# New token-to-partition layout (four consecutive tokens per partition), with the matching rank count, column reordering, projection slices and engine split

A Trainium2 kernel in raw Bass, reviewed for correctness before it was run.

## The reference

~~~python
import numpy as np
import jax
import jax.numpy as jnp
def _softmax(x, axis=-1):
    return jax.nn.softmax(x, axis=axis)
def _gelu(x):
    return jax.nn.gelu(x, approximate=True)
def _silu(x):
    return jax.nn.silu(x)
def _sigmoid(x):
    return jax.nn.sigmoid(x)
def _layernorm(x, axis=-1, eps=1e-05):
    m = jnp.mean(x, axis=axis, keepdims=True)
    v = jnp.var(x, axis=axis, keepdims=True)
    return (x - m) / jnp.sqrt(v + eps)
def _scatter_add(tgt, idx, src, axis=0):
    return tgt.at[idx].add(src)
def _segment_sum(src, seg, n):
    return jax.ops.segment_sum(src, seg, n)
kernel_name = 'mk_prb_d1_jaxref_r8_05ca56'
def setup_inputs(seed: int=0):
    np.random.seed(seed)
    _w = jnp.asarray
    def _L0_attn_setup():
        import jax, jax.numpy as jnp
        import numpy as np
        EPS = 1e-06
        def _causal_depthwise_conv(x, conv_w, conv_b):
            B, L, d = x.shape
            lhs = jnp.transpose(x, (0, 2, 1))
            out = jax.lax.conv_general_dilated(lhs, conv_w, window_strides=(1,), padding=[(3, 0)], feature_group_count=d, dimension_numbers=('NCH', 'OIH', 'NCH'))
            out = out + conv_b[None, :, None]
            return jnp.transpose(out, (0, 2, 1))
        key = jax.random.key(seed)
        ks = jax.random.split(key, 8)
        B, L, d = (4, 512, 128)
        x = jax.random.normal(ks[0], (B, L, d), dtype=jnp.float32)
        conv_w = jax.random.normal(ks[1], (d, 1, 4), dtype=jnp.float32) * 0.02
        conv_b = jnp.zeros((d,), dtype=jnp.float32)
        lim = 1.0 / np.sqrt(d)
        W_r = jax.random.uniform(ks[2], (d, d), jnp.float32, -lim, lim)
        b_r = jax.random.uniform(ks[3], (d,), jnp.float32, -lim, lim)
        W_i = jax.random.uniform(ks[4], (d, d), jnp.float32, -lim, lim)
        b_i = jax.random.uniform(ks[5], (d,), jnp.float32, -lim, lim)
        log_a = jnp.full((d,), 7.5, dtype=jnp.float32)
        W_out = jax.random.uniform(ks[6], (d, d), jnp.float32, -lim, lim)
        gamma = jnp.ones((d,), dtype=jnp.float32)
        return {'x': x, 'conv_w': conv_w, 'conv_b': conv_b, 'W_r': W_r, 'b_r': b_r, 'W_i': W_i, 'b_i': b_i, 'log_a': log_a, 'W_out': W_out, 'gamma': gamma}
    _L0_attn_in = _L0_attn_setup()
    def _L0_ffn_setup():
        import math
        import jax, jax.numpy as jnp
        import numpy as np
        B, S, D, F, E = (8, 256, 128, 512, 8)
        CAPACITY_FACTOR = 1.0
        key = jax.random.key(seed)
        k1, k2, k3, k4 = jax.random.split(key, 4)
        x = jax.random.normal(k1, (B, S, D), dtype=jnp.float32)
        Wr = jax.random.normal(k2, (D, E), dtype=jnp.float32) * (1.0 / math.sqrt(D))
        W1 = jax.random.normal(k3, (E, D, F), dtype=jnp.float32) * (1.0 / math.sqrt(D))
        W2 = jax.random.normal(k4, (E, F, D), dtype=jnp.float32) * (1.0 / math.sqrt(F))
        return {'x': x, 'Wr': Wr, 'W1': W1, 'W2': W2}
    _L0_ffn_in = _L0_ffn_setup()
    _d = {'L0_attn_x': _L0_attn_in['x'], 'L0_attn_conv_w': _L0_attn_in['conv_w'], 'L0_attn_conv_b': _L0_attn_in['conv_b'], 'L0_attn_W_r': _L0_attn_in['W_r'], 'L0_attn_b_r': _L0_attn_in['b_r'], 'L0_attn_W_i': _L0_attn_in['W_i'], 'L0_attn_b_i': _L0_attn_in['b_i'], 'L0_attn_log_a': _L0_attn_in['log_a'], 'L0_attn_W_out': _L0_attn_in['W_out'], 'L0_attn_gamma': _L0_attn_in['gamma'], 'L0_ffn_Wr': _L0_ffn_in['Wr'], 'L0_ffn_W1': _L0_ffn_in['W1'], 'L0_ffn_W2': _L0_ffn_in['W2']}
    _x0 = _d['L0_attn_x']
    _d['L0_attn_x'] = jax.random.normal(jax.random.fold_in(jax.random.key(seed), 1), (16, 256, 128), dtype=_x0.dtype)
    del _x0
    return _d
def reference(L0_attn_x, L0_attn_conv_w, L0_attn_conv_b, L0_attn_W_r, L0_attn_b_r, L0_attn_W_i, L0_attn_b_i, L0_attn_log_a, L0_attn_W_out, L0_attn_gamma, L0_ffn_Wr, L0_ffn_W1, L0_ffn_W2):
    def _L0_attn_ref(x, conv_w, conv_b, W_r, b_r, W_i, b_i, log_a, W_out, gamma):
        import jax, jax.numpy as jnp
        import numpy as np
        EPS = 1e-06
        def _causal_depthwise_conv(x, conv_w, conv_b):
            B, L, d = x.shape
            lhs = jnp.transpose(x, (0, 2, 1))
            out = jax.lax.conv_general_dilated(lhs, conv_w, window_strides=(1,), padding=[(3, 0)], feature_group_count=d, dimension_numbers=('NCH', 'OIH', 'NCH'))
            out = out + conv_b[None, :, None]
            return jnp.transpose(out, (0, 2, 1))
        B, L, d = x.shape
        x_conv = _causal_depthwise_conv(x, conv_w, conv_b)
        r_t = jax.nn.sigmoid(x_conv @ W_r.T + b_r)
        i_t = jax.nn.sigmoid(x_conv @ W_i.T + b_i)
        a_base = jax.nn.sigmoid(log_a)
        a_t = a_base[None, None, :] ** (8.0 * r_t)
        inp = i_t * x_conv
        scale = jnp.sqrt(jnp.clip(1.0 - a_t * a_t, 0.0))
        def step(h, ab):
            a, b = ab
            h = a * h + b
            return (h, h)
        xs = (jnp.moveaxis(a_t, 1, 0), jnp.moveaxis(scale * inp, 1, 0))
        h0 = jnp.zeros((B, d), dtype=x.dtype)
        _, hs = jax.lax.scan(step, h0, xs)
        out = jnp.moveaxis(hs, 0, 1)
        out = out @ W_out.T
        rms = jax.lax.rsqrt(jnp.mean(out * out, axis=-1, keepdims=True) + EPS)
        return out * rms * gamma
    def _L0_ffn_ref(x, Wr, W1, W2):
        import math
        import jax, jax.numpy as jnp
        import numpy as np
        B, S, D, F, E = (8, 256, 128, 512, 8)
        CAPACITY_FACTOR = 1.0
        b, s, d = x.shape
        t = b * s
        cap = max(math.ceil(t * CAPACITY_FACTOR / E), 1)
        xf = x.reshape(t, d)
        probs = jax.nn.softmax(xf.astype(jnp.float32) @ Wr, axis=-1)
        eidx = jnp.argmax(probs, axis=-1)
        p_tok = jnp.take_along_axis(probs, eidx[:, None], axis=1)[:, 0]
        onehot = jax.nn.one_hot(eidx, E, dtype=jnp.int32)
        rank_all = jnp.cumsum(onehot, axis=0) - onehot
        rank = jnp.take_along_axis(rank_all, eidx[:, None], axis=1)[:, 0]
        keep = rank < cap
        slot = jnp.where(keep, rank, cap)
        dispatch = jnp.zeros((E, cap + 1), dtype=jnp.int32).at[eidx, slot].set(jnp.arange(t, dtype=jnp.int32))
        valid = jnp.zeros((E, cap + 1), dtype=bool).at[eidx, slot].set(keep)
        dispatch = dispatch[:, :cap]
        valid = valid[:, :cap]
        xe = xf[dispatch]
        h = jnp.maximum(jnp.einsum('ecd,edf->ecf', xe, W1), 0.0)
        ye = jnp.einsum('ecf,efd->ecd', h, W2)
        pe = p_tok[dispatch]
        ye = ye * (pe * valid.astype(ye.dtype))[:, :, None]
        y = jnp.zeros((t, d), dtype=x.dtype).at[dispatch.reshape(-1)].add(ye.reshape(E * cap, d).astype(x.dtype))
        return y.reshape(b, s, d)
    x = L0_attn_x
    xn = _layernorm(x, axis=-1)
    x = x + _L0_attn_ref(xn, L0_attn_conv_w, L0_attn_conv_b, L0_attn_W_r, L0_attn_b_r, L0_attn_W_i, L0_attn_b_i, L0_attn_log_a, L0_attn_W_out, L0_attn_gamma) + _L0_ffn_ref(xn, L0_ffn_Wr, L0_ffn_W1, L0_ffn_W2)
    return x
_drawn_inputs = setup_inputs
def setup_inputs(seed=0):
    import zlib
    import numpy as np
    out = dict(_drawn_inputs(seed))
    spreads = {'L0_attn_conv_b': (0.0, 0.1), 'L0_attn_log_a': (7.5, 0.2), 'L0_attn_gamma': (1.0, 0.2)}
    factors = {'L0_attn_W_r': 6.597, 'L0_attn_b_r': 8.0, 'L0_attn_b_i': 2.676}
    for name, (base, spread) in spreads.items():
        noise = np.random.default_rng([zlib.crc32(name.encode()), seed]).standard_normal(out[name].shape)
        drawn = base * np.exp(spread * noise) if base else spread * noise
        out[name] = jnp.asarray(drawn.astype(out[name].dtype))
    for name, factor in factors.items():
        out[name] = (out[name] * factor).astype(out[name].dtype)
    return out
~~~

## The kernel before

This version passed the check below.

Parts that the change does not touch are left out, as marked.

~~~python
from contextlib import ExitStack
import concourse.bass as bass
from concourse import mybir
F32 = mybir.dt.float32
I32 = mybir.dt.int32
F16 = mybir.dt.float16
F32R = mybir.dt.float32r
ALU = mybir.AluOpType
ACT = mybir.ActivationFunctionType
AX_X = mybir.AxisListType.X
P = 128
B, L, D = 16, 256, 128
T = B * L
E, F = 8, 512
CAP = T // E
C = 4
TC = T // C
SC = TC // L
NH = 8
HT = T // NH
NT = T // P
KF = F // P
WW = F + KF * D
ST = CAP // P
NS = E * ST
TAPS = 4
LN_EPS = 1e-5
RMS_EPS = 1e-6
LOGA_FLOOR = -20.0
ROUND = 1.5 * 2.0 ** 30
ROUTER = 0
WR_T, WI_T, WO_T = E, E + D, E + 2 * D
CONV_W = E + 3 * D
CONV_B, BIAS_R, BIAS_I, LOG_A = (CONV_W + TAPS + i for i in range(4))
NPAR = LOG_A + 1
def rglru_moe_kernel(nc, x, params, gamma, weights, xn_rows, y_rows, out):
    x_rows = x.rearrange("b l d -> (b l) d")
    out_rows = out.rearrange("b l d -> (b l) d")
    def tile_rows(dram, t0, nt):
        return dram[t0 * P:(t0 + nt) * P, :].rearrange("(t p) d -> p t d", p=P)
    def own_rows(dram, t0, nt):
        return dram[0:T, :].rearrange("(p t) d -> p t d", t=NT)[:, t0:t0 + nt, :]
    def tiles(buf, t0, nt):
        return buf[:, t0 * D:(t0 + nt) * D].rearrange("p (t d) -> p t d", d=D)
    with ExitStack() as ctx:
        def sb(name, shape, dt=F32):
            return ctx.enter_context(nc.sbuf_tensor(name, shape, dt))
        def psum(name):
            return ctx.enter_context(nc.psum_tensor(name, [P, 512], F32))
        def sem(name):
            return ctx.enter_context(nc.semaphore(name))
        par = sb("par", [P, NPAR])
# ... lines 53 to 55 left out
        w_lo = sb("w_lo", [P, 2, F], F32R)
        x_tok = sb("x_tok", [P, NT * D])
        xn_tok = sb("xn_tok", [P, NT * D])
        xnT = sb("xnT", [P, T])
        xc = sb("xc", [P, T])
        dec = sb("dec", [P, T])
        inp = sb("inp", [P, T])
        sca = sb("sca", [P, T])
        h_sb = sb("h_sb", [P, KF * CAP])
        xg_hi = sb("xg_hi", [P, CAP], F32R)
        xg_lo = sb("xg_lo", [P, CAP], F32R)
        ident = sb("ident", [P, P])
        centre = sb("centre", [P, P])
        w_router = sb("w_router", [P, P])
        diag = sb("diag", [P, TAPS, P])
        ones = sb("ones", [P, P], F16)
        later = sb("later", [P, P], F16)
        offset = sb("offset", [P, E * NT], F16)
        tok_id = sb("tok_id", [P, NT], F16)
        block_id = sb("block_id", [P, ST, NT], F16)
        slot_in = sb("slot_in", [P, ST])
        spare = sb("spare", [P, E, ST])
        emask = sb("emask", [P, NT, E])
        tmask = sb("tmask", [P, E, NT])
        eps = sb("eps", [P, 3])
        quarter = eps[:, 2:3]
        stats = sb("stats", [P, NT, 3])
        std = sb("std", [P, NT])
        rstd = sb("rstd", [P, NT])
        nmr = sb("nmr", [P, NT])
# ... lines 86 to 135 left out
        UNITS = ((0, 4), (4, 4), (8, 8), (16, 8), (24, 8))
        NU = len(UNITS)
# ... lines 138 to 160 left out
        centre_done = sem("centre_done")
        centre_mm = sem("centre_mm")
        router_w = sem("router_w")
        tp_done = sem("tp_done")
        xT_act = sem("xT_act")
        xT_dve = sem("xT_dve")
        xn_tp = sem("xn_tp")
        xnT_done = sem("xnT_done")
        logits_done = sem("logits_done")
        route = sem("route")
        onehot_done = sem("onehot_done")
        run_done = sem("run_done")
        before_done = sem("before_done")
        shift_done = sem("shift_done")
        scaled_done = sem("scaled_done")
        exp_done = sem("exp_done")
        hi_done = sem("hi_done")
        low_done = sem("low_done")
        table_done = sem("table_done")
        dump_done = sem("dump_done")
        idx_done = sem("idx_done")
        prob_done = sem("prob_done")
        conv_mm = sem("conv_mm")
        conv_act = sem("conv_act")
        conv_dve = sem("conv_dve")
# ... lines 186 to 204 left out
        xg_done = sem("xg_done")
        xg_lo_done = sem("xg_lo_done")
        h_mm = sem("h_mm")
        h_done = sem("h_done")
        y_mm = sem("y_mm")
        y_done = sem("y_done")
        scattered = sem("scattered")
        y_in = [sem(f"y_in{n}") for n in range(NH)]
        weighed = sem("weighed")
        final_done = sem("final_done")
        stored = sem("stored")
        block = ctx.enter_context(nc.Block())
        POOL_TILES = (2, 3, 6, 7, 10, 11, 14, 15, 18, 19, 23, 24, 26, 27, 30, 31)
        ACT_TILES = (0, 1, 4, 5, 8, 9, 13, 16, 17, 22, 25, 28, 29)
        DVE_TILES = (12, 20, 21)
        DVE_HALVES = (7,)
        PE_CONV = 2
        def normalised(eng, n):
            for done, mine in ((norm_dve, DVE_TILES), (norm_act, ACT_TILES), (norm_pool, POOL_TILES)):
                count = sum(t < 4 * (n + 1) for t in mine)
                if count:
                    eng.wait_ge(done, count)
        def transposed(eng, n):
            if n in DVE_HALVES:
                eng.wait_ge(xT_dve, sum(m <= n for m in DVE_HALVES))
            else:
                eng.wait_ge(xT_act, n + 1 - sum(m <= n for m in DVE_HALVES))
        def convolved(eng, n):
            if n < PE_CONV:
# ... lines 234 to 236 left out
        PE_AT = {0: "gates1", 1: "gates3", 4: "project0", 5: "project2", 6: "project4", 7: "project6 project7"}
        PE_AFTER = {0: "gates2", 4: "project1", 5: "project3", 6: "project5"}
        ACT_AT = {0: "decay0 gates1", 1: "gates3", 2: "decay3", 3: "scale1", 7: "squares6 squares7"}
        ACT_AFTER = {0: "gates2 decay1", 1: "decay2", 2: "scale0", 3: "scale2 scale3", 4: "squares0 squares1",
                     5: "squares2 squares3", 6: "squares4 squares5"}
        DVE_AT = {0: "gated0 clip0", 1: "gated1", 2: "gated3 clip2"}
        DVE_LATE = {1: "clip1 gated2", 2: "clip3", 3: "recur0 recur1", 4: "recur2 recur3", 5: "rows0 rows1",
                    6: "rows2 rows3 rows4", 7: "rows5 rows6 rows7"}
        DVE_AFTER = {}
        def stages(plan, e, names):
            for word in plan.get(e, "").split():
                stage = word.rstrip("0123456789")
                names[stage](int(word[len(stage):]))
        @block.sync
        def _(sp):
            for u, (t0, nt) in enumerate(UNITS):
                sp.dma_start(tiles(x_tok, t0, nt), tile_rows(x_rows, t0, nt)).then_inc(x_in[u], 16)
            for e in range(2):
                sp.dma_start(w_raw[:, e, :], weights[:, e * WW:(e + 1) * WW]).then_inc(w_in[e], 16)
            sp.dma_start(gam[:, :], gamma.partition_broadcast(P)).then_inc(gam_in, 16)
            for u, (t0, nt) in enumerate(UNITS):
                normalised(sp, (t0 + nt) // 4 - 1)
                sp.dma_start(own_rows(xn_rows, t0, nt), tiles(xn_tok, t0, nt)).then_inc(xn_out, 16)
            sp.wait_ge(zeroed, 1)
            for c in range(C):
                sp.dma_start(y_rows[c * TC:(c + 1) * TC, :].rearrange("(p j) d -> p (j d)", p=P),
                             zeros).then_inc(zero_out, 16)
            for e in range(2, E):
                sp.dma_start(w_raw[:, e, :], weights[:, e * WW:(e + 1) * WW]).then_inc(w_in[e], 16)
            sp.wait_ge(scattered, 16 * NS)
            for n in range(NH):
                sp.dma_start(tiles(ybuf, 4 * n, 4), own_rows(y_rows, 4 * n, 4)).then_inc(y_in[n], 16)
            for n in range(0, NH, 2):
                sp.wait_ge(final_done, n + 1)
                sp.dma_start(tile_rows(out_rows, 4 * n, 4), tiles(ybuf, 4 * n, 4)).then_inc(stored, 16)
            sp.wait_ge(stored, 16 * NH)
        @block.gpsimd
        def _(pool):
            g = nc.gpsimd
            exact = dict(allow_small_or_imprecise_dtypes=True)
            g.memset(eps[:, 0:1], LN_EPS).then_inc(eps_done, 1)
            g.memset(eps[:, 1:2], RMS_EPS).then_inc(eps_done, 1)
            g.memset(eps[:, 2:3], 0.25).then_inc(eps_done, 1)
            g.memset(ident[:, :], 0.0).then_inc(fill, 1)
            g.memset(ones[:, :], 1.0).then_inc(fill, 1)
            g.memset(later[:, :], 0.0).then_inc(fill, 1)
            pool.wait_ge(fill, 1)
            g.affine_select(out=ident[:, :], in_=ident[:, :], compare_op=ALU.not_equal, fill=1.0, base=0,
                            pattern=[[-1, P]], channel_multiplier=1).then_inc(ident_done, 1)
            pool.wait_ge(fill, 3)
            g.affine_select(out=later[:, :], in_=later[:, :], compare_op=ALU.is_ge, fill=-1.0, base=0,
                            pattern=[[1, P]], channel_multiplier=-1).then_inc(consts, 1)
            g.iota(tok_id[:, :], [[1, NT]], base=-T // 2, channel_multiplier=NT, **exact).then_inc(consts, 1)
            g.iota(block_id[:, :, :], [[P, ST], [0, NT]], base=0, channel_multiplier=0, **exact).then_inc(consts, 1)
            g.iota(slot_in[:, :], [[P, ST]], base=0, channel_multiplier=1, **exact).then_inc(consts, 1)
            g.iota(spare[:, :, :], [[CAP, E], [P, ST]], base=T // 2, channel_multiplier=1,
                   **exact).then_inc(consts, 1)
            def normalise(u):
                t0, nt = UNITS[u]
                pool.wait_ge(nmr_done, u + 1)
                for t in range(t0, t0 + nt):
                    if t in POOL_TILES:
                        g.tensor_scalar(xn_tok[:, t * D:(t + 1) * D], x_tok[:, t * D:(t + 1) * D], rstd[:, t:t + 1],
                                        nmr[:, t:t + 1], ALU.mult, ALU.add).then_inc(norm_pool, 1)
            def number(part):
                v0, v1 = part * P // 4, (part + 1) * P // 4
# ... lines 303 to 312 left out
            for k in range(TAPS):
                g.tensor_scalar(diag[:, k, :], ident[:, :], par[:, CONV_W + k:CONV_W + k + 1], 0.0, ALU.mult,
                                ALU.add).then_inc(diag_done, 1)
            normalise(4)
            def gather(e):
# ... lines 318 to 326 left out
            pool.wait_ge(xn_out, 16 * NU)
            pool.wait_ge(xn_tp, NH)
            pool.wait_ge(idx_done, 1)
            AHEAD = 4
            for e in range(AHEAD):
                gather(e)
            pool.wait_ge(idx_done, 2)
            pool.wait_ge(zero_out, 16 * C)
            for e in range(E):
                scatter(e)
                if e + AHEAD < E:
                    gather(e + AHEAD)
        @block.tensor
        def _(pe):
            mm = nc.tensor.matmul
            pe.wait_ge(ident_done, 1)
            for _ in range(10):
                mm(bank[7][:, 0:P], ident[:, :], ident[:, :], start=True, stop=True)
            def router(n):
                if n == 0:
                    pe.wait_ge(router_w, 1)
                transposed(pe, n)
                for t in range(4 * n, 4 * n + 4):
                    last = mm(bank[6][:, t * E:t * E + D], xT[:, t * P:(t + 1) * P], w_router[:, :],
                              start=True, stop=True)
                last.then_inc(logits_done, 1)
            for n in range(NH):
                for u, (t0, nt) in enumerate(UNITS):
                    if t0 == 4 * n:
                        pe.wait_ge(x_in[u], 16)
                if n >= 2:
                    transposed(pe, n - 2)
                for i in range(4):
                    t = 4 * n + i
                    last = nc.tensor.transpose(tp[n % 2][:, i * P:(i + 1) * P],
                                               x_tok[:, t * D:(t + 1) * D], ident[:, :])
                last.then_inc(tp_done, 1)
                if n == 0:
                    pe.wait_ge(par_in, 16)
                    pe.wait_ge(centre_done, 1)
                    mm(centred, centre[:, :], par[:, ROUTER:ROUTER + D], start=True, stop=True).then_inc(centre_mm, 1)
                if n >= 1:
                    router(n - 1)
            router(NH - 1)
            def columns_of(n):
                normalised(pe, n)
                if n >= 4:
                    pe.wait_ge(xnT_done, n - 3)
                elif n >= 2:
                    transposed(pe, NH - 4 + n)
                for i in range(4):
                    t = 4 * n + i
                    last = nc.tensor.transpose(xn_bank[n % 4][:, i * P:(i + 1) * P],
                                               xn_tok[:, t * D:(t + 1) * D], ident[:, :])
                last.then_inc(xn_tp, 1)
            for n in range(4):
                columns_of(n)
            def conv(n, first, last_tap):
                if n == 0 and first == 0:
                    pe.wait_ge(diag_done, TAPS)
                if first == 0:
                    pe.wait_ge(xnT_done, n + 1)
                cols = slice(n * HT, (n + 1) * HT)
                bnk = conv_bank[n % 2][:, :]
                src = xnT[:, cols].rearrange("d (s l) -> d s l", l=L)
                dst = bnk.rearrange("d (s l) -> d s l", l=L)
                for back in range(first, last_tap):
                    if back == 0:
                        ins = mm(bnk, diag[:, TAPS - 1, :], xnT[:, cols], start=True, stop=False)
                    else:
                        ins = mm(dst[:, :, back:], diag[:, TAPS - 1 - back, :], src[:, :, 0:L - back],
                                 start=False, stop=(back == TAPS - 1))
                if last_tap == TAPS:
                    ins.then_inc(conv_mm, 1)
            def gate_half(c, i):
                n = 4 * c + i
                convolved(pe, 2 * c + i % 2)
                if n >= 2:
                    pe.wait_ge(gate_free, n - 1)
                else:
                    pe.wait_ge(xnT_done, NH)
                w = WR_T if i < 2 else WI_T
                mm(gate[n % 2][:, :], par[:, w:w + D], xc[:, c * TC + (i % 2) * HT:c * TC + (i % 2 + 1) * HT],
                   start=True, stop=True).then_inc(gate_mm, 1)
            def gates(c):
                for i in range(4):
                    gate_half(c, i)
            pe.wait_ge(masks, 3)
            pe.wait_ge(consts, 5)
            mm(before, ones[:, :], offset[:, :], start=True, stop=False)
            pe.wait_ge(onehot_done, 1)
            mm(before, later[:, :], onehot[:, :, :].rearrange("p e t -> p (e t)"), start=False, stop=False)
            pe.wait_ge(run_done, 1)
            mm(before, ones[:, :], run[:, :, :].rearrange("p e t -> p (e t)"), start=False,
               stop=True).then_inc(before_done, 1)
            mm(totals, ones[:, :], run[:, :, NT - 1], start=True, stop=True).then_inc(before_done, 1)
            for n in range(4, NH):
                columns_of(n)
            pe.wait_ge(shift_done, 1)
            pe.wait_ge(hi_done, 1)
            for t in range(NT):
                if t % (NT // 4) == 0:
                    pe.wait_ge(low_done, t // (NT // 4) + 1)
                last = mm(table, low_eq[:, :, t], hi_val[:, :, :, t].rearrange("p e s -> p (e s)"),
                          start=(t == 0), stop=(t == NT - 1))
            last.then_inc(table_done, 1)
            conv(0, 0, TAPS)
            conv(1, 0, TAPS)
            def turn(e):
# ... lines 436 to 440 left out
                for i in range(ST):
                    s = e * ST + i
                    last = nc.tensor.transpose(xg_bank[:, i * P:(i + 1) * P],
                                               gathered[:, s * D:(s + 1) * D], ident[:, :])
                last.then_inc(xg_tp, 1)
            def up(e):
                pe.wait_ge(xg_lo_done, e + 1)
                pe.wait_ge(w_lo_done, e + 1)
                for k in range(KF):
# ... lines 450 to 455 left out
                    mm(b, w_hi[:, e % 2, w], xg_lo[:, :], start=False, stop=False)
                    mm(b, w_lo[:, e % 2, w], xg_hi[:, :], start=False, stop=True).then_inc(h_mm, 1)
            def down(e):
                if e == 0:
# ... lines 460 to 462 left out
                for s in range(ST):
                    for k in range(KF):
                        if s == 0:
                            pe.wait_ge(h_done, KF * e + k + 1)
                        last = mm(tile_of(e, s), h_sb[:, k * CAP + s * P:k * CAP + (s + 1) * P],
                                  w_raw[:, e, F + k * D:F + (k + 1) * D], start=(k == 0), stop=(k == KF - 1))
                    if s == ST - 1 or e == E - 1:
                        last.then_inc(y_mm, 1)
            def project(n):
                pe.wait_ge(scan_done, n // 2 + 1)
                if n >= 3:
                    pe.wait_ge(attn_done, 4 * (n - 2))
                else:
                    pe.wait_ge(gate_free, 4 * C)
                    pe.wait_ge(dump_done, 1)
                for i in range(4):
                    t = 4 * n + i
                    last = mm(obank[n % 3][:, i * D:(i + 1) * D], hs[:, t * P:(t + 1) * P],
                              par[:, WO_T:WO_T + D], start=True, stop=True)
                last.then_inc(o_mm, 1)
            names = {"gates": gates, "project": project}
            turn(0)
            gate_half(0, 0)
            gate_half(0, 1)
            up(0)
            gate_half(0, 2)
            gate_half(0, 3)
            for e in range(E):
                if e + 1 < E:
                    turn(e + 1)
# ... lines 493 to 498 left out
        def _(act):
            a = nc.scalar.activation
            act.dma_start(par[:, :], params).then_inc(par_in, 16)
            nc.scalar.preload_act_table_set("sqrt_and_others")
            def root(u):
                t0, nt = UNITS[u]
                if u == 0:
                    act.wait_ge(eps_done, 3)
                act.wait_ge(stat_done, (t0 + nt) // 2)
                a(std[:, t0:t0 + nt], stats[:, t0:t0 + nt, 2], ACT.Sqrt, bias=eps[:, 0:1],
                  scale=1.0 / D).then_inc(std_done, 1)
            def normalise(u):
                t0, nt = UNITS[u]
                act.wait_ge(nmr_done, u + 1)
                for t in range(t0, t0 + nt):
                    if t in ACT_TILES:
                        a(xn_tok[:, t * D:(t + 1) * D], x_tok[:, t * D:(t + 1) * D], ACT.Identity,
                          scale=rstd[:, t:t + 1], bias=nmr[:, t:t + 1]).then_inc(norm_act, 1)
            def untile(n):
                act.wait_ge(tp_done, n + 1)
                a(xT[:, n * HT:(n + 1) * HT], tp[n % 2][:, :], ACT.Copy).then_inc(xT_act, 1)
            def keep_columns(n):
                act.wait_ge(xn_tp, n + 1)
                a(xnT[:, n * HT:(n + 1) * HT], xn_bank[n % 4][:, :], ACT.Copy).then_inc(xnT_done, 1)
            root(0)
            untile(0)
            normalise(0)
            root(1)
            untile(1)
            normalise(1)
            untile(2)
            root(2)
            untile(3)
            untile(4)
            root(3)
            untile(5)
            untile(6)
            root(4)
            normalise(2)
            normalise(3)
            normalise(4)
            for n in range(NH):
                keep_columns(n)
            def lead(e):
                act.wait_ge(w_in[e], 16)
                if e >= 2:
                    act.wait_ge(h_mm, KF * (e - 1))
                a(w_hi[:, e % 2, :], w_raw[:, e, 0:F], ACT.Copy).then_inc(w_hi_done, 1)
            nc.scalar.preload_act_table_set("natural_log_exp_and_others")
            act.wait_ge(coef, 1)
            a(lna[:, 1:2], lna[:, 0:1], ACT.Exp, scale=-1.0).then_inc(lna_act, 1)
            lead(0)
            lead(1)
            act.wait_ge(scaled_done, 1)
            a(shifted[:, :, :], shifted[:, :, :], ACT.Exp).then_inc(exp_done, 1)
            def biased(n):
                act.wait_ge(conv_mm, n + 1)
                a(xc[:, n * HT:(n + 1) * HT], conv_bank[n % 2][:, :], ACT.Identity,
                  bias=par[:, CONV_B:CONV_B + 1]).then_inc(conv_act, 1)
            def gate_half(c, i):
                n = 4 * c + i
                dst, bias = (dec, 0) if i < 2 else (inp, 1)
                act.wait_ge(gate_mm, n + 1)
                if c == 2 and i == 2:
                    act.wait_ge(low_done, 4)
                o = c * TC + (i % 2) * HT
                a(dst[:, o:o + HT], gate[n % 2][:, :], ACT.Tanh, bias=half_b[:, bias:bias + 1],
# ... lines 566 to 569 left out
            def decay(c):
                cols = slice(c * TC, (c + 1) * TC)
                if c == 0:
                    act.wait_ge(coef, 6)
                    act.wait_ge(zero_out, 16 * C)
                act.wait_ge(gate_free, 4 * c + 2)
                a(dec[:, cols], dec[:, cols], ACT.Exp, bias=lna[:, 5:6], scale=lna[:, 5:6]).then_inc(decay_done, 1)
                act.wait_ge(decay_done, c + 1)
                a(sca[:, cols], dec[:, cols], ACT.Square).then_inc(square_done, 1)
            def columns(e):
                act.wait_ge(xg_tp, e + 1)
                a(xg_hi[:, :], xg_bank[:, :], ACT.Copy).then_inc(xg_done, 1)
            def relu(e):
                for k in range(KF):
                    n = e * KF + k
                    act.wait_ge(h_mm, n + 1)
                    a(h_sb[:, k * CAP:(k + 1) * CAP], hbank[n % 3][:, :], ACT.Relu).then_inc(h_done, 1)
            def scale(c):
                cols = slice(c * TC, (c + 1) * TC)
                act.wait_ge(clip_done, c + 1)
                a(sca[:, cols], sca[:, cols], ACT.Sqrt, bias=quarter).then_inc(scale_done, 1)
            def squares(n):
                act.wait_ge(o_mm, n + 1)
                for i in range(4):
                    t = 4 * n + i
                    if t >= 1:
                        act.wait_ge(ssq_done, t)
                    a(sq[:, :], obank[n % 3][:, i * D:(i + 1) * D], ACT.Square,
                      accum_out=ssq[:, t:t + 1]).then_inc(ssq_done, 1)
                act.wait_ge(ssq_done, 4 * (n + 1))
                a(rms[:, 4 * n:4 * n + 4], ssq[:, 4 * n:4 * n + 4], ACT.Sqrt, bias=eps[:, 1:2],
                  scale=1.0 / D).then_inc(rms_std, 1)
            act.wait_ge(coef, 5)
            a(lna[:, 4:5], lna[:, 3:4], ACT.Ln).then_inc(lna_act, 1)
            nc.scalar.preload_act_table_set("exp_and_others")
            biased(0)
            biased(1)
            columns(0)
            act.wait_ge(coef, 4)
            gate_half(0, 0)
            gate_half(0, 1)
# ... lines 611 to 618 left out
                if e + 1 < E:
                    relu(e + 1)
                if e + 2 < E:
                    lead(e + 2)
                stages(ACT_AFTER, e, names)
            def weigh(n):
                act.wait_ge(y_in[n], 16)
                for t in range(4 * n, 4 * n + 4):
                    a(ybuf[:, t * D:(t + 1) * D], ybuf[:, t * D:(t + 1) * D], ACT.Copy,
                      scale=prob[:, t:t + 1]).then_inc(weighed, 1)
            def store(n):
                act.wait_ge(final_done, n + 1)
                act.dma_start(tile_rows(out_rows, 4 * n, 4), tiles(ybuf, 4 * n, 4)).then_inc(stored, 16)
            act.wait_ge(prob_done, 1)
            weigh(1)
            weigh(3)
            store(1)
            weigh(5)
            store(3)
            weigh(7)
            store(5)
            store(7)
        @block.vector
        def _(dve):
            v = nc.vector
            v.memset(emask[:, :, :], 1.0).then_inc(masks, 1)
            v.memset(tmask[:, :, :], 1.0).then_inc(masks, 1)
            v.memset(offset[:, :], -(P / 2 + 0.5) / P).then_inc(masks, 1)
            v.memset(zeros, 0.0).then_inc(zeroed, 1)
            dve.wait_ge(masks, 2)
            v.memset(emask[:, :, 0:1], 0.0).then_inc(masks, 1)
            v.memset(tmask[:, :, 0:1], 0.0).then_inc(masks, 1)
            dve.wait_ge(ident_done, 1)
            v.tensor_scalar(centre[:, :], ident[:, :], -1.0 / D, None, ALU.add).then_inc(centre_done, 1)
            log_a = par[:, LOG_A:LOG_A + 1]
            def moments(u):
                t0, nt = UNITS[u]
                dve.wait_ge(x_in[u], 16)
                for t in range(t0, t0 + nt, 2):
                    v.bn_stats(stats[:, t:t + 2, :].rearrange("p t c -> p (t c)"),
                               x_tok[:, t * D:(t + 2) * D].rearrange("p (j d) -> p d j", j=2)
                               ).then_inc(stat_done, 1)
            def inverse(u):
                t0, nt = UNITS[u]
                cols = slice(t0, t0 + nt)
                dve.wait_ge(std_done, u + 1)
                v.reciprocal(rstd[:, cols], std[:, cols]).then_inc(rstd_done, 1)
                dve.wait_ge(rstd_done, u + 1)
                v.scalar_tensor_tensor(nmr[:, cols], stats[:, cols, 1], -1.0, rstd[:, cols], ALU.mult,
                                       ALU.mult).then_inc(nmr_done, 1)
            def normalise(u):
                t0, nt = UNITS[u]
                for t in range(t0, t0 + nt):
                    if t in DVE_TILES:
                        v.tensor_scalar(xn_tok[:, t * D:(t + 1) * D], x_tok[:, t * D:(t + 1) * D], stats[:, t, 1:2],
                                        rstd[:, t:t + 1], ALU.subtract, ALU.mult).then_inc(norm_dve, 1)
            def untile(n):
                dve.wait_ge(tp_done, n + 1)
                v.tensor_copy(xT[:, n * HT:(n + 1) * HT], tp[n % 2][:, :]).then_inc(xT_dve, 1)
            moments(0)
            dve.wait_ge(centre_mm, 1)
            v.tensor_copy(w_router[:, :], centred).then_inc(router_w, 1)
            inverse(0)
            v.tensor_scalar(lna[:, 0:1], log_a, LOGA_FLOOR, None, ALU.max).then_inc(coef, 1)
            v.tensor_scalar(lna[:, 6:7], log_a, -LOGA_FLOOR, 0.0, ALU.add, ALU.min).then_inc(coef, 1)
            v.tensor_scalar(half_b[:, :], par[:, BIAS_R:BIAS_I + 1], 0.5, None, ALU.mult).then_inc(coef, 1)
            moments(1)
            inverse(1)
            moments(2)
            moments(3)
            inverse(2)
            inverse(3)
            moments(4)
            untile(7)
            inverse(4)
            normalise(2)
            normalise(3)
            results = [0]
            def put(ins):
                results[0] += 1
                ins.then_inc(route, 1)
                return results[0]
            def need(n):
                dve.wait_ge(route, n)
            def per_token(ap):
                return ap.unsqueeze(2).to_broadcast([P, NT, E])
            lg = logits.rearrange("p (t e) -> p t e", e=E)
            dve.wait_ge(logits_done, NH)
            need(put(v.tensor_reduce(top[:, :], lg, AX_X, ALU.max)))
            need(put(v.tensor_tensor(eq[:, :, :], lg, per_token(top[:, :]), ALU.is_equal)))
# ... lines 709 to 712 left out
            v.scalar_tensor_tensor(onehot[:, :, :].rearrange("p e t -> p t e"), nth[:, :, :], 1.0, eq[:, :, :],
                                   ALU.is_equal, ALU.mult).then_inc(onehot_done, 1)
            dve.wait_ge(onehot_done, 1)
            v.tensor_tensor_scan(run[:, :, :].rearrange("p e t -> p (e t)"),
                                 tmask[:, :, :].rearrange("p e t -> p (e t)"),
                                 onehot[:, :, :].rearrange("p e t -> p (e t)"), 0.0, ALU.mult,
                                 ALU.add).then_inc(run_done, 1)
            v.tensor_tensor(shifted[:, :, :], lg, per_token(top[:, :]), ALU.subtract).then_inc(shift_done, 1)
            dve.wait_ge(before_done, 2)
# ... lines 722 to 725 left out
            low = put(v.scalar_tensor_tensor(lo16[:, :], rank[:, :], P / 2 - 0.5, hi16[:, :], ALU.add, ALU.subtract))
            def over(ap, n):
                return ap.unsqueeze(1).to_broadcast([P, n, NT])
            dve.wait_ge(consts, 5)
# ... lines 730 to 743 left out
            need(put(v.tensor_tensor(dump[:, :, :], empty[:, :, :], spare[:, :, :], ALU.mult)))
            v.tensor_scalar(dump[:, :, :], dump[:, :, :], float(T // 2), None, ALU.add).then_inc(dump_done, 1)
            dve.wait_ge(dump_done, 1)
            dve.wait_ge(table_done, 1)
            v.tensor_scalar(idx_in[:, :], table, float(T // 2), None, ALU.add).then_inc(idx_done, 1)
            v.tensor_tensor(idx_out[:, :], table, dump[:, :, :].rearrange("p e s -> p (e s)"),
                            ALU.add).then_inc(idx_done, 1)
            v.tensor_tensor(shifted[:, :, :], shifted[:, :, :], per_token(rstd[:, :]), ALU.mult).then_inc(scaled_done, 1)
            dve.wait_ge(lna_act, 1)
            v.tensor_scalar(lna[:, 2:3], lna[:, 1:2], 1.0, None, ALU.add).then_inc(coef, 1)
            dve.wait_ge(coef, 4)
            v.reciprocal(lna[:, 3:4], lna[:, 2:3]).then_inc(coef, 1)
# ... lines 756 to 764 left out
            need(kept)
            v.tensor_tensor(prob[:, :], prob[:, :], keep[:, :], ALU.mult).then_inc(prob_done, 1)
            dve.wait_ge(lna_act, 2)
            v.tensor_scalar(lna[:, 5:6], lna[:, 4:5], lna[:, 6:7], 4.0, ALU.add, ALU.mult).then_inc(coef, 1)
            taps = [0]
            def convolve(first, last):
                cols = slice(first * HT, last * HT)
                src = xnT[:, cols].rearrange("d (s l) -> d s l", l=L)
# ... lines 773 to 788 left out
            def clip(c):
                cols = slice(c * TC, (c + 1) * TC)
                dve.wait_ge(square_done, c + 1)
                v.tensor_scalar(sca[:, cols], sca[:, cols], 1.0, -0.25, ALU.min, ALU.mult).then_inc(clip_done, 1)
            def gated(c):
                cols = slice(c * TC, (c + 1) * TC)
# ... lines 795 to 797 left out
                v.scalar_tensor_tensor(inp[:, cols], inp[:, cols], 1.0, xc[:, cols], ALU.add,
                                       ALU.mult).then_inc(gated_done, 1)
            def recur(c):
                cols = slice(c * TC, (c + 1) * TC)
                dve.wait_ge(scale_done, c + 1)
                dve.wait_ge(gated_done, c + 1)
                v.tensor_tensor(inp[:, cols], inp[:, cols], sca[:, cols], ALU.mult).then_inc(input_done, 1)
                dve.wait_ge(input_done, c + 1)
                for s in range(SC):
                    o = c * TC + s * L
                    last = v.tensor_tensor_scan(hs[:, o:o + L], dec[:, o:o + L], inp[:, o:o + L], 0.0,
                                                ALU.mult, ALU.add)
                last.then_inc(scan_done, 1)
            def evict(e):
                if e < E - 1:
# ... lines 813 to 819 left out
            def rows(n):
# ... lines 821 to 825 left out
                for i in range(4):
                    t = 4 * n + i
                    v.scalar_tensor_tensor(attn[:, t * D:(t + 1) * D], obank[n % 3][:, i * D:(i + 1) * D],
                                           rms[:, t:t + 1], gam[:, :], ALU.mult, ALU.mult).then_inc(attn_done, 1)
                dve.wait_ge(attn_done, 4 * (n + 1))
                cols = slice(4 * n * D, 4 * (n + 1) * D)
                v.tensor_tensor(x_tok[:, cols], x_tok[:, cols], attn[:, cols], ALU.add).then_inc(sum_done, 1)
            def taps_of_chunk(c):
                convolve(2 * c, 2 * c + 2)
            names = {"gated": gated, "clip": clip, "recur": recur, "rows": rows}
            dve.wait_ge(xnT_done, NH)
            taps_of_chunk(1)
            weights_rest(1)
# ... lines 839 to 851 left out
            for n in range(NH):
# ... lines 853 to 859 left out
                else:
                    cols = slice(n * HT, (n + 1) * HT)
                    dve.wait_ge(weighed, 4 * (n // 2 + 1))
                    last = v.tensor_tensor(ybuf[:, cols], ybuf[:, cols], x_tok[:, cols], ALU.add)
                last.then_inc(final_done, 1)
def kernel(**inputs):
    import numpy as _np
# ... lines 867 to 882 left out
    args = [nc.dram_tensor(n, v.shape, mybir.dt.from_np(v.dtype), kind="ExternalInput").ap()
            for n, v in arrays.items()]
    xn_rows = nc.dram_tensor("xn_rows", (T, D), F32, kind="Internal").ap()
    y_rows = nc.dram_tensor("y_rows", (2 * T, D), F32, kind="Internal").ap()
    out = nc.dram_tensor("out_0", (B, L, D), F32, kind="ExternalOutput").ap()
# ... lines 888 to 891 left out
~~~

## The change

Each partition now loads and stores four consecutive tokens as one contiguous run, so the x and out transfers move 2 KiB pieces instead of 512-byte rows. The capacity rank is rebuilt for this order from `later`, a new `others` matrix and a new fp16 identity. ScalarE puts the transposed columns back in sequence order for the convolution and scan, and the projection picks every fourth column. The transposed-x copies and normalise tiles are shared out again between ScalarE, GpSimd and VectorE to shorten the prologue.

~~~diff
--- before.py
+++ after.py
@@ -36,9 +36,13 @@
 def rglru_moe_kernel(nc, x, params, gamma, weights, xn_rows, y_rows, out):
     x_rows = x.rearrange("b l d -> (b l) d")
     out_rows = out.rearrange("b l d -> (b l) d")
     def tile_rows(dram, t0, nt):
-        return dram[t0 * P:(t0 + nt) * P, :].rearrange("(t p) d -> p t d", p=P)
+        return dram[t0 * P:(t0 + nt) * P, :].rearrange("(n p j) d -> p n (j d)", p=P, j=4)
+    def fours(buf, t0, nt):
+        return buf[:, t0 * D:(t0 + nt) * D].rearrange("p (n f) -> p n f", f=4 * D)
+    def in_order(half):
+        return half.rearrange("d (j p) -> d p j", j=4)
     def own_rows(dram, t0, nt):
         return dram[0:T, :].rearrange("(p t) d -> p t d", t=NT)[:, t0:t0 + nt, :]
     def tiles(buf, t0, nt):
         return buf[:, t0 * D:(t0 + nt) * D].rearrange("p (t d) -> p t d", d=D)
@@ -69,8 +73,10 @@
         w_router = sb("w_router", [P, P])
         diag = sb("diag", [P, TAPS, P])
         ones = sb("ones", [P, P], F16)
         later = sb("later", [P, P], F16)
+        others = sb("others", [P, P], F16)
+        ident16 = sb("ident16", [P, P], F16)
         offset = sb("offset", [P, E * NT], F16)
         tok_id = sb("tok_id", [P, NT], F16)
         block_id = sb("block_id", [P, ST, NT], F16)
         slot_in = sb("slot_in", [P, ST])
@@ -169,8 +175,9 @@
         logits_done = sem("logits_done")
         route = sem("route")
         onehot_done = sem("onehot_done")
         run_done = sem("run_done")
+        others_done = sem("others_done")
         before_done = sem("before_done")
         shift_done = sem("shift_done")
         scaled_done = sem("scaled_done")
         exp_done = sem("exp_done")
@@ -213,12 +220,12 @@
         weighed = sem("weighed")
         final_done = sem("final_done")
         stored = sem("stored")
         block = ctx.enter_context(nc.Block())
-        POOL_TILES = (2, 3, 6, 7, 10, 11, 14, 15, 18, 19, 23, 24, 26, 27, 30, 31)
-        ACT_TILES = (0, 1, 4, 5, 8, 9, 13, 16, 17, 22, 25, 28, 29)
-        DVE_TILES = (12, 20, 21)
-        DVE_HALVES = (7,)
+        POOL_TILES = (2, 3, 6, 7, 10, 11, 14, 15, 18, 19, 22, 23, 26, 27, 30, 31)
+        ACT_TILES = (0, 1, 4, 5, 8, 9, 16, 17, 24, 25)
+        DVE_TILES = (12, 13, 20, 21, 28, 29)
+        DVE_HALVES = (3, 5, 7)
         PE_CONV = 2
         def normalised(eng, n):
             for done, mine in ((norm_dve, DVE_TILES), (norm_act, ACT_TILES), (norm_pool, POOL_TILES)):
                 count = sum(t < 4 * (n + 1) for t in mine)
@@ -249,9 +256,9 @@
                 names[stage](int(word[len(stage):]))
         @block.sync
         def _(sp):
             for u, (t0, nt) in enumerate(UNITS):
-                sp.dma_start(tiles(x_tok, t0, nt), tile_rows(x_rows, t0, nt)).then_inc(x_in[u], 16)
+                sp.dma_start(fours(x_tok, t0, nt), tile_rows(x_rows, t0, nt)).then_inc(x_in[u], 16)
             for e in range(2):
                 sp.dma_start(w_raw[:, e, :], weights[:, e * WW:(e + 1) * WW]).then_inc(w_in[e], 16)
             sp.dma_start(gam[:, :], gamma.partition_broadcast(P)).then_inc(gam_in, 16)
             for u, (t0, nt) in enumerate(UNITS):
@@ -267,9 +274,9 @@
             for n in range(NH):
                 sp.dma_start(tiles(ybuf, 4 * n, 4), own_rows(y_rows, 4 * n, 4)).then_inc(y_in[n], 16)
             for n in range(0, NH, 2):
                 sp.wait_ge(final_done, n + 1)
-                sp.dma_start(tile_rows(out_rows, 4 * n, 4), tiles(ybuf, 4 * n, 4)).then_inc(stored, 16)
+                sp.dma_start(tile_rows(out_rows, 4 * n, 4), fours(ybuf, 4 * n, 4)).then_inc(stored, 16)
             sp.wait_ge(stored, 16 * NH)
         @block.gpsimd
         def _(pool):
             g = nc.gpsimd
@@ -339,9 +346,9 @@
         @block.tensor
         def _(pe):
             mm = nc.tensor.matmul
             pe.wait_ge(ident_done, 1)
-            for _ in range(10):
+            for _ in range(7):
                 mm(bank[7][:, 0:P], ident[:, :], ident[:, :], start=True, stop=True)
             def router(n):
                 if n == 0:
                     pe.wait_ge(router_w, 1)
@@ -410,15 +417,22 @@
                    start=True, stop=True).then_inc(gate_mm, 1)
             def gates(c):
                 for i in range(4):
                     gate_half(c, i)
+            def of_halves(ap):
+                return ap.rearrange("p (e n j) -> p e n j", e=E, j=4)
+            def to_halves(ap):
+                return ap.unsqueeze(3).to_broadcast([P, E, NH, 4])
             pe.wait_ge(masks, 3)
             pe.wait_ge(consts, 5)
             mm(before, ones[:, :], offset[:, :], start=True, stop=False)
             pe.wait_ge(onehot_done, 1)
-            mm(before, later[:, :], onehot[:, :, :].rearrange("p e t -> p (e t)"), start=False, stop=False)
+            for j in range(4):
+                mm(of_halves(before), later[:, :], to_halves(onehot[:, :, j::4]), start=False, stop=False)
             pe.wait_ge(run_done, 1)
-            mm(before, ones[:, :], run[:, :, :].rearrange("p e t -> p (e t)"), start=False,
+            pe.wait_ge(others_done, 2)
+            mm(of_halves(before), others[:, :], to_halves(run[:, :, 3::4]), start=False, stop=False)
+            mm(before, ident16[:, :], run[:, :, :].rearrange("p e t -> p (e t)"), start=False,
                stop=True).then_inc(before_done, 1)
             mm(totals, ones[:, :], run[:, :, NT - 1], start=True, stop=True).then_inc(before_done, 1)
             for n in range(4, NH):
                 columns_of(n)
@@ -475,10 +489,9 @@
                 else:
                     pe.wait_ge(gate_free, 4 * C)
                     pe.wait_ge(dump_done, 1)
                 for i in range(4):
-                    t = 4 * n + i
-                    last = mm(obank[n % 3][:, i * D:(i + 1) * D], hs[:, t * P:(t + 1) * P],
+                    last = mm(obank[n % 3][:, i * D:(i + 1) * D], hs[:, n * HT + i:(n + 1) * HT:4],
                               par[:, WO_T:WO_T + D], start=True, stop=True)
                 last.then_inc(o_mm, 1)
             names = {"gates": gates, "project": project}
             turn(0)
@@ -518,24 +531,22 @@
                 act.wait_ge(tp_done, n + 1)
                 a(xT[:, n * HT:(n + 1) * HT], tp[n % 2][:, :], ACT.Copy).then_inc(xT_act, 1)
             def keep_columns(n):
                 act.wait_ge(xn_tp, n + 1)
-                a(xnT[:, n * HT:(n + 1) * HT], xn_bank[n % 4][:, :], ACT.Copy).then_inc(xnT_done, 1)
+                a(xnT[:, n * HT:(n + 1) * HT].rearrange("d (p j) -> d p j", j=4), in_order(xn_bank[n % 4][:, :]), ACT.Copy).then_inc(xnT_done, 1)
             root(0)
             untile(0)
+            untile(1)
+            root(1)
             normalise(0)
-            root(1)
-            untile(1)
-            normalise(1)
             untile(2)
             root(2)
-            untile(3)
+            normalise(1)
             untile(4)
             root(3)
-            untile(5)
+            normalise(2)
             untile(6)
             root(4)
-            normalise(2)
             normalise(3)
             normalise(4)
             for n in range(NH):
                 keep_columns(n)
@@ -627,9 +638,9 @@
                     a(ybuf[:, t * D:(t + 1) * D], ybuf[:, t * D:(t + 1) * D], ACT.Copy,
                       scale=prob[:, t:t + 1]).then_inc(weighed, 1)
             def store(n):
                 act.wait_ge(final_done, n + 1)
-                act.dma_start(tile_rows(out_rows, 4 * n, 4), tiles(ybuf, 4 * n, 4)).then_inc(stored, 16)
+                act.dma_start(tile_rows(out_rows, 4 * n, 4), fours(ybuf, 4 * n, 4)).then_inc(stored, 16)
             act.wait_ge(prob_done, 1)
             weigh(1)
             weigh(3)
             store(1)
@@ -649,8 +660,10 @@
             v.memset(emask[:, :, 0:1], 0.0).then_inc(masks, 1)
             v.memset(tmask[:, :, 0:1], 0.0).then_inc(masks, 1)
             dve.wait_ge(ident_done, 1)
             v.tensor_scalar(centre[:, :], ident[:, :], -1.0 / D, None, ALU.add).then_inc(centre_done, 1)
+            v.tensor_scalar(others[:, :], ident[:, :], -1.0, 1.0, ALU.mult, ALU.add).then_inc(others_done, 1)
+            v.tensor_copy(ident16[:, :], ident[:, :]).then_inc(others_done, 1)
             log_a = par[:, LOG_A:LOG_A + 1]
             def moments(u):
                 t0, nt = UNITS[u]
                 dve.wait_ge(x_in[u], 16)
@@ -684,16 +697,19 @@
             v.tensor_scalar(half_b[:, :], par[:, BIAS_R:BIAS_I + 1], 0.5, None, ALU.mult).then_inc(coef, 1)
             moments(1)
             inverse(1)
             moments(2)
+            untile(3)
+            inverse(2)
             moments(3)
-            inverse(2)
+            untile(5)
             inverse(3)
             moments(4)
             untile(7)
             inverse(4)
             normalise(2)
             normalise(3)
+            normalise(4)
             results = [0]
             def put(ins):
                 results[0] += 1
                 ins.then_inc(route, 1)
~~~

## The check

The check is the build for the chip, then a run in the instruction-level simulator with its race detector on. The run must end, and the outputs must be finite and agree with the reference within bounds. The ways it can end:

A. it passes
B. a data race: two accesses to the same memory (SBUF, PSUM or DRAM) that nothing orders, a PSUM bank conflict among them
C. a semaphore race: a wait that different increments can meet, or an increment or clear that is not ordered with a wait and can change what the wait sees
D. deadlock or hang: instructions wait on each other for ever, whether the build finds the cycle, the simulator stops, or the run times out
E. NaN or inf turns up in an output or on the way
F. wrong values: finite, but they differ from the reference by more than the check allows
G. a read of memory that was never written or still holds another tile's data, or an access out of bounds
H. the build refuses the kernel: no space, an operand or instruction that the hardware rules do not allow, or a check of the builder such as low-precision accumulation
I. the chip stops the program with an error

## The review, before the run

**Layout.** `"(n p j) d -> p n (j d)"` puts token 512n+4p+j in tile t=4n+j, partition p. Every unit has nt of 4 or 8, so `fours` gives [128, 1 or 2, 512] on both sides. Both `out` store sites use `fours`. `own_rows`, `tok_id` and `y_rows` name a token by p*NT+t, which is only a label, so gather and scatter stay consistent. Logits, `prob`, `x_tok` and `ybuf` are all indexed by (p, t).

**Sequence order.** `xn_bank` holds columns as (j p). `in_order` reads them as p, j and the output is viewed as `"d (p j) -> d p j"`, so `xnT` column 512n+4p+j is that token. The convolution and scan therefore see true order. `hs[:, n * HT + i:(n + 1) * HT:4]` has 128 columns, tokens 512n+4p+i, matching tile 4n+i of `x_tok`. `project` waits for `scan_done` n//2+1, which covers half n.

**Rank.** This is the most intricate part. The inclusive count for (m, 4n+j) must have three parts:
- Partitions k<m contribute everything through half n.
- Partitions k>m contribute everything through half n-1.
- Partition m contributes its own run through t.

`others` times `run[:, :, 3::4]` gives all k≠m through half n. Four `later` products subtract the four one-hots of half n for k>m, since `later[k, m]` is -1 where k>m. `ident16` adds m's own run. The -64.5 offset is unchanged, so `rank` keeps its meaning. The `later`, `others`, `ident16`, `onehot` and `run` values are small integers, exact in fp16 and fp32.

**Accumulation.** Only the offset matmul has `start=True`, and it covers all 256 columns. The remaining six use `start=False`, so they add under the written-bit rule on the Trainium skill's page "PSUM — Partial Sum Buffer". Output and moving shapes are both [8, 8, 4]. The stepped slices give 8 entries for each j, including 3::4, because the count rounds up.

**New constants.** VectorE writes `others` and `ident16` after `ident_done`. Each increments `others_done`, and PE waits for 2 before using either.

**Transposed halves.** With `DVE_HALVES = (3, 5, 7)`, `xT_dve` targets are 1, 2, 3. `xT_act` targets for 0, 1, 2, 4, 6 are 1 to 5. Both engines issue them in that order. PE reuses `tp[n % 2]` only after `transposed(pe, n - 2)`, so ScalarE's and VectorE's reads of bank tp[1] are both ordered before the next write. `columns_of(2)` and `columns_of(3)` wait for halves 6 and 7.

**Deadlock walk.**
- ScalarE `untile(1)` needs `tp_done` 2, which depends only on `ident_done`, x_in, `par_in` and `centre_done`.
- `root(1)` needs stat 4, which follows `inverse(0)`, fed by `root(0)`.
- VectorE `untile(3)` needs `tp_done` 4, which needs only halves 0 and 1 copied.
- `inverse(2)` needs `root(2)`, which needs stat 8, issued before `untile(3)`.
- `untile(5)` needs `tp_done` 6, hence half 3, already done by VectorE.
- `inverse(3)` needs `root(3)`, after ScalarE's `untile(4)` (`tp_done` 5) and stat 12.
- `untile(7)` needs half 5 from VectorE and half 4 from ScalarE, both earlier.

No cycle exists.

**Normalise tiles.** The sets hold 16, 10 and 6 tiles and cover 0 to 31 once. VectorE now calls `normalise(4)` for 28 and 29. Its `rstd` reads follow `rstd_done` 5, and its `stats` reads are ordered through `root(4)` and `std_done`. `normalised` counts from the same tuples.

**Build.** Two [128, 128] fp16 tiles add 512 bytes per partition, and there is one more semaphore. The moving pattern has three free dimensions, one of step 0. The stationary `hs` slice has step 4. All are ordinary.

**Least trust.** The broadcast and stepped operands of the `before` group, and any hidden line with a hard-coded `xT_act` count. The visible code always goes through `transposed`.

Chances: A 0.88, B 0.03, C 0.01, D 0.02, E 0.005, F 0.025, G 0.01, H 0.015, I 0.005.

Forecast: A.

## The result

The version passed the check. It also gave the right result on a Trainium2 chip.

## Which parts matter

Each of these was run through the same check:

- the change without its part at lines 414 to 480 (from `pe.wait_ge(masks, 3)`) of the kernel before: gave wrong values ("output 0 (16, 256, 128): relative error 1.142e-01 (under 2e-2 is asked for); farthest at (15, 147, 112): -1.385162115097046 for 0.8147544860839844")
- the change without its part at lines 522 to 631 (from `a(xnT[:, n * HT:(n + 1) * HT], xn_bank[n % 4][:, :], ACT.Copy).then_in`) of the kernel before: failed with a data race ("PsumBankConflict: PSUM bank conflict (core 0): Activation READ(bank1) and the earlier DVE READ(bank1) both use PSUM bank 1, partitions 0-31, and nothing orders them: the earlier instruction is DVE instruction #26 and engine Activation is only synchronized with DVE instructions through #25. Two engines may not access one 2048-byte PSUM bank within the same 32-partition quadrant at the same time, reads included and whether or not their bytes overlap (here partitions 0-127 on DVE and 0-127 on Activation): the bank is one single-ported RAM per partition and ")

## Why

The change replaces one token order with another, so every place that names a token by tile and partition has to agree. It also moves PSUM reads between two engines.

**Token order.** `"(n p j) d -> p n (j d)"` with `j=4` puts token 512n+4p+j in partition p, tile 4n+j.
- `xn_bank` is filled tile by tile, so its columns run j first and then p. `in_order` and the output view `"d (p j) -> d p j"` write token order into `xnT`, which the taps and the scan need.
- `hs[:, n * HT + i:(n + 1) * HT:4]` then picks tokens 512n+4p+i, the content of tile 4n+i in `x_tok`.
- Loads and both store sites share `tile_rows` and `fours`. The `own_rows` row number is only a private label.

**Rank.** At (m, 4n+j), partitions other than m count through half n. Partitions above m must lose half n, and m itself counts through its own tile.
- `others` with `run[:, :, 3::4]` gives the first part.
- Four `later` products subtract the second, because `later[k, m]` is -1 where k > m.
- `ident16` with `run` gives the third.

In the `before` group only the `offset` product has `start=True`, and it covers all 256 columns, so the six that follow add. A second `start=True` there would discard partial sums (not run).

The run without lines 414 to 480 restored the old rank group and the old contiguous `hs` slice together. It gave relative error 1.142e-01 where under 2e-2 is asked for. At least one of the two parts is therefore needed for the values. By the code each is, but the run does not separate them.

**Bank tp[1].** Halves 1, 3, 5 and 7 use `tp[1]`. ScalarE reads half 1 and VectorE reads 3, 5 and 7. PE overwrites the bank only after `transposed(pe, n - 2)`, and each reader waits for `tp_done`, so PE's write stands between any two readers. The `xT_dve` targets are 1, 2, 3. The `xT_act` targets for halves 0, 1, 2, 4, 6 are 1 to 5, one increment for each `untile` left on ScalarE.

The run without lines 522 to 631 shows the slip. ScalarE kept its old `untile(3)` while VectorE had gained one, and both waited only for `tp_done` 4. The tool names `DVE instruction #26`. Counting VectorE instructions without waits:
- six memsets, then `centre`, `others`, `ident16` make 9;
- `moments(0)` 11, the `w_router` copy 12, `inverse(0)` 14, three `coef` operations 17;
- `moments(1)` 19, `inverse(1)` 21, `moments(2)` 25, `untile(3)` 26.

ScalarE is "only synchronized with DVE instructions through #25". That fits `root(2)`, which waits for `stat_done` 8, the last of `moments(2)`, and in the old order stands just before `untile(3)`.

**Waits.** `others_done` gets two increments, and PE waits for 2 before using `others` or `ident16`. The three tile tuples hold 16, 10 and 6 tiles and cover 0 to 31 once. VectorE's new `normalise(4)` call produces tiles 28 and 29. Without it `norm_dve` would stop at 4 and a wait for 6 would never be met (not run).

**Not settled.** The second run stopped at the race, so it says nothing about the value of the `xnT` reorder or of ScalarE's `fours` store, which it also removed. The load and store layout, the 7 warm-up matmuls and the tile split were not run alone. No timing is shown.

## On a chip

The version also gave the right result on a Trainium2 chip, so the values are confirmed there, though the number of runs is not stated. A bank collision depends on timing, and the Trainium skill's page "PSUM — Partial Sum Buffer" says the hardware neither arbitrates nor stalls. The assurance across other timings therefore rests on the waits in the code and the race detector.

## The review in hindsight

The forecast was right. Two steps decided it. One was the three-part statement of the rank, matched term by term to `others`, `later` and `ident16`. The other was the note that PE reuses `tp[n % 2]` only after `transposed(pe, n - 2)`, so that the reads by ScalarE and VectorE are separated. The runs with parts left out fail in these two areas: wrong values without the rank and projection part, and a bank conflict without the ScalarE part.

One step of the deadlock walk is incomplete. "VectorE `untile(3)` needs `tp_done` 4, which needs only halves 0 and 1 copied" skips `router(0)` and `router(1)`. Both stand before those transposes in PE's order, and `router(0)` waits for `router_w`. VectorE issues the `w_router` copy well before `untile(3)`, so the conclusion stands, but that line should have been cited.

## What to carry to other kernels

When work on a PSUM bank moves from one engine to another, check that it is removed from the old engine as well as added to the new one. Two engines reading the same bank and 32-partition quadrant after the same wait, with nothing ordering the two reads, can conflict even though neither writes, as the second run shows. When the order of tokens over partitions and tiles changes, rederive every prefix count and every column slice from the formula for the token number. A mismatch there can give finite wrong values with no other error, as the first run shows.
